# Gate projection of the second conv layer: row-half matmuls, PSUM bank layout, and the waits around them

A Trainium2 kernel in raw Bass, reviewed for correctness before it was run.

## The reference

~~~python
import numpy as np
import jax
import jax.numpy as jnp
def _softmax(x, axis=-1):
    return jax.nn.softmax(x, axis=axis)
def _gelu(x):
    return jax.nn.gelu(x, approximate=True)
def _silu(x):
    return jax.nn.silu(x)
def _sigmoid(x):
    return jax.nn.sigmoid(x)
def _layernorm(x, axis=-1, eps=1e-05):
    m = jnp.mean(x, axis=axis, keepdims=True)
    v = jnp.var(x, axis=axis, keepdims=True)
    return (x - m) / jnp.sqrt(v + eps)
def _scatter_add(tgt, idx, src, axis=0):
    return tgt.at[idx].add(src)
def _segment_sum(src, seg, n):
    return jax.ops.segment_sum(src, seg, n)
kernel_name = 'mk_metaformer_d2_conv_nhwc128_r4_13f1d5'
def setup_inputs(seed: int=0):
    np.random.seed(seed)
    _w = jnp.asarray
    def _rec_inputs():
        import jax
        import jax.numpy as jnp
        _gk = jax.random.key(seed)
        x = -0.000125 + 0.9999 * jax.random.normal(jax.random.fold_in(_gk, 1), (1, 128, 128, 32), jnp.float32)
        return x
    x = _rec_inputs()
    def _L0_conv_setup():
        import jax, jax.numpy as jnp
        import numpy as np
        EPS = 1e-05
        def _layernorm(x, w, b):
            mu = jnp.mean(x, axis=-1, keepdims=True)
            var = jnp.mean(jnp.square(x - mu), axis=-1, keepdims=True)
            return (x - mu) * jax.lax.rsqrt(var + EPS) * w + b
        key = jax.random.key(seed)
        ks = jax.random.split(key, 8)
        B, N, D = (1, 128, 32)
        x = jax.random.normal(ks[0], (B, N, N, D), dtype=jnp.float32)
        mask = jnp.round(jax.random.uniform(ks[1], (B, N, N), dtype=jnp.float32) * 0.6 + 0.4)
        ln1_w = jnp.ones((D,), jnp.float32)
        ln1_b = jnp.zeros((D,), jnp.float32)
        ln2_w = jnp.ones((D // 2,), jnp.float32)
        ln2_b = jnp.zeros((D // 2,), jnp.float32)
        sd = 1.0 / np.sqrt(D)
        pi_w = jax.random.normal(ks[2], (D, D), jnp.float32) * sd
        pi_b = jnp.zeros((D,), jnp.float32)
        gi_w = jax.random.normal(ks[3], (D, D), jnp.float32) * sd
        gi_b = jnp.ones((D,), jnp.float32)
        sd2 = 1.0 / np.sqrt(D // 2)
        po_w = jax.random.normal(ks[4], (D // 2, D), jnp.float32) * sd2
        po_b = jnp.zeros((D,), jnp.float32)
        go_w = jax.random.normal(ks[5], (D // 2, D), jnp.float32) * sd2
        go_b = jnp.ones((D,), jnp.float32)
        return {'x': x, 'mask': mask, 'ln1_w': ln1_w, 'ln1_b': ln1_b, 'pi_w': pi_w, 'pi_b': pi_b, 'gi_w': gi_w, 'gi_b': gi_b, 'ln2_w': ln2_w, 'ln2_b': ln2_b, 'po_w': po_w, 'po_b': po_b, 'go_w': go_w, 'go_b': go_b}
    _L0_conv_all = _L0_conv_setup()
    _L0_conv_in = {k: v for k, v in _L0_conv_all.items() if k in ('mask', 'ln1_w', 'ln1_b', 'pi_w', 'pi_b', 'gi_w', 'gi_b', 'ln2_w', 'ln2_b', 'po_w', 'po_b', 'go_w', 'go_b')}
    del _L0_conv_all
    def _L0_ffn_setup():
        import jax, jax.numpy as jnp
        import numpy as np
        BN_EPS = 1e-05
        key = jax.random.key(seed)
        k1, k2, k3 = jax.random.split(key, 3)
        B, T, I, H = (16, 512, 32, 32)
        x = jax.random.normal(k1, (B, T, I), dtype=jnp.float32)
        W = jax.random.normal(k2, (H, I), dtype=jnp.float32) * (1.0 / np.sqrt(I))
        V = jnp.linalg.qr(jax.random.normal(k3, (H, H), dtype=jnp.float32))[0]
        gamma = jnp.ones((H,), dtype=jnp.float32)
        beta = jnp.zeros((H,), dtype=jnp.float32)
        return {'x': x, 'W': W, 'V': V, 'gamma': gamma, 'beta': beta}
    _L0_ffn_all = _L0_ffn_setup()
    _L0_ffn_in = {k: v for k, v in _L0_ffn_all.items() if k in ('W', 'V', 'gamma', 'beta')}
    del _L0_ffn_all
    def _L1_conv_setup():
        import jax, jax.numpy as jnp
        import numpy as np
        EPS = 1e-05
        def _layer_norm(x, w, b):
            mu = jnp.mean(x, axis=-1, keepdims=True)
            var = jnp.var(x, axis=-1, keepdims=True)
            return (x - mu) * jax.lax.rsqrt(var + EPS) * w + b
        key = jax.random.key(seed)
        ks = jax.random.split(key, 8)
        B, N, CZ, CH = (1, 128, 32, 32)
        s = 0.02
        return {'z': jax.random.normal(ks[0], (B, N, N, CZ), dtype=jnp.float32), 'mask': jnp.ones((B, N, N), dtype=jnp.float32), 'ln_in_w': jnp.ones((CZ,), jnp.float32), 'ln_in_b': jnp.zeros((CZ,), jnp.float32), 'w_ap': jax.random.normal(ks[1], (CZ, CH), jnp.float32) * s, 'b_ap': jnp.zeros((CH,), jnp.float32), 'w_ag': jax.random.normal(ks[2], (CZ, CH), jnp.float32) * s, 'b_ag': jnp.ones((CH,), jnp.float32), 'w_bp': jax.random.normal(ks[3], (CZ, CH), jnp.float32) * s, 'b_bp': jnp.zeros((CH,), jnp.float32), 'w_bg': jax.random.normal(ks[4], (CZ, CH), jnp.float32) * s, 'b_bg': jnp.ones((CH,), jnp.float32), 'ln_out_w': jnp.ones((CH,), jnp.float32), 'ln_out_b': jnp.zeros((CH,), jnp.float32), 'w_z': jax.random.normal(ks[5], (CH, CZ), jnp.float32) * s, 'b_z': jnp.zeros((CZ,), jnp.float32), 'w_g': jax.random.normal(ks[6], (CZ, CZ), jnp.float32) * s, 'b_g': jnp.ones((CZ,), jnp.float32)}
    _L1_conv_all = _L1_conv_setup()
    _L1_conv_in = {k: v for k, v in _L1_conv_all.items() if k in ('mask', 'ln_in_w', 'ln_in_b', 'w_ap', 'b_ap', 'w_ag', 'b_ag', 'w_bp', 'b_bp', 'w_bg', 'b_bg', 'ln_out_w', 'ln_out_b', 'w_z', 'b_z', 'w_g', 'b_g')}
    del _L1_conv_all
    def _L1_ffn_setup():
        import jax, jax.numpy as jnp
        import numpy as np
        B, N, D, C, E, K = (8, 2048, 32, 32, 8, 2)
        key = jax.random.key(seed)
        k0, k1, k2 = jax.random.split(key, 3)
        x = jax.random.normal(k0, (B, N, D), dtype=jnp.float32)
        router_w = jax.random.normal(k1, (D, E), dtype=jnp.float32) * 0.05
        router_b = jnp.zeros((E,), dtype=jnp.float32)
        expert_w = jax.random.normal(k2, (E, D, C), dtype=jnp.float32) * (1.0 / np.sqrt(D))
        expert_b = jnp.zeros((E, C), dtype=jnp.float32)
        return {'x': x, 'router_w': router_w, 'router_b': router_b, 'expert_w': expert_w, 'expert_b': expert_b}
    _L1_ffn_all = _L1_ffn_setup()
    _L1_ffn_in = {k: v for k, v in _L1_ffn_all.items() if k in ('router_w', 'router_b', 'expert_w', 'expert_b')}
    del _L1_ffn_all
    return {'x': x, 'L0_conv_mask': _L0_conv_in['mask'], 'L0_conv_ln1_w': _L0_conv_in['ln1_w'], 'L0_conv_ln1_b': _L0_conv_in['ln1_b'], 'L0_conv_pi_w': _L0_conv_in['pi_w'], 'L0_conv_pi_b': _L0_conv_in['pi_b'], 'L0_conv_gi_w': _L0_conv_in['gi_w'], 'L0_conv_gi_b': _L0_conv_in['gi_b'], 'L0_conv_ln2_w': _L0_conv_in['ln2_w'], 'L0_conv_ln2_b': _L0_conv_in['ln2_b'], 'L0_conv_po_w': _L0_conv_in['po_w'], 'L0_conv_po_b': _L0_conv_in['po_b'], 'L0_conv_go_w': _L0_conv_in['go_w'], 'L0_conv_go_b': _L0_conv_in['go_b'], 'L0_ffn_W': _L0_ffn_in['W'], 'L0_ffn_V': _L0_ffn_in['V'], 'L0_ffn_gamma': _L0_ffn_in['gamma'], 'L0_ffn_beta': _L0_ffn_in['beta'], 'L1_conv_mask': _L1_conv_in['mask'], 'L1_conv_ln_in_w': _L1_conv_in['ln_in_w'], 'L1_conv_ln_in_b': _L1_conv_in['ln_in_b'], 'L1_conv_w_ap': _L1_conv_in['w_ap'], 'L1_conv_b_ap': _L1_conv_in['b_ap'], 'L1_conv_w_ag': _L1_conv_in['w_ag'], 'L1_conv_b_ag': _L1_conv_in['b_ag'], 'L1_conv_w_bp': _L1_conv_in['w_bp'], 'L1_conv_b_bp': _L1_conv_in['b_bp'], 'L1_conv_w_bg': _L1_conv_in['w_bg'], 'L1_conv_b_bg': _L1_conv_in['b_bg'], 'L1_conv_ln_out_w': _L1_conv_in['ln_out_w'], 'L1_conv_ln_out_b': _L1_conv_in['ln_out_b'], 'L1_conv_w_z': _L1_conv_in['w_z'], 'L1_conv_b_z': _L1_conv_in['b_z'], 'L1_conv_w_g': _L1_conv_in['w_g'], 'L1_conv_b_g': _L1_conv_in['b_g'], 'L1_ffn_router_w': _L1_ffn_in['router_w'], 'L1_ffn_router_b': _L1_ffn_in['router_b'], 'L1_ffn_expert_w': _L1_ffn_in['expert_w'], 'L1_ffn_expert_b': _L1_ffn_in['expert_b']}
def reference(x, L0_conv_mask, L0_conv_ln1_w, L0_conv_ln1_b, L0_conv_pi_w, L0_conv_pi_b, L0_conv_gi_w, L0_conv_gi_b, L0_conv_ln2_w, L0_conv_ln2_b, L0_conv_po_w, L0_conv_po_b, L0_conv_go_w, L0_conv_go_b, L0_ffn_W, L0_ffn_V, L0_ffn_gamma, L0_ffn_beta, L1_conv_mask, L1_conv_ln_in_w, L1_conv_ln_in_b, L1_conv_w_ap, L1_conv_b_ap, L1_conv_w_ag, L1_conv_b_ag, L1_conv_w_bp, L1_conv_b_bp, L1_conv_w_bg, L1_conv_b_bg, L1_conv_ln_out_w, L1_conv_ln_out_b, L1_conv_w_z, L1_conv_b_z, L1_conv_w_g, L1_conv_b_g, L1_ffn_router_w, L1_ffn_router_b, L1_ffn_expert_w, L1_ffn_expert_b):
    import jax
    import jax.numpy as jnp
    def _L0_conv_ref(x, mask, ln1_w, ln1_b, pi_w, pi_b, gi_w, gi_b, ln2_w, ln2_b, po_w, po_b, go_w, go_b):
        import jax, jax.numpy as jnp
        import numpy as np
        EPS = 1e-05
        def _layernorm(x, w, b):
            mu = jnp.mean(x, axis=-1, keepdims=True)
            var = jnp.mean(jnp.square(x - mu), axis=-1, keepdims=True)
            return (x - mu) * jax.lax.rsqrt(var + EPS) * w + b
        h = _layernorm(x, ln1_w, ln1_b)
        pi_out = h @ pi_w + pi_b
        gi_logits = h @ gi_w + gi_b
        g = pi_out * jax.nn.sigmoid(gi_logits) * mask[..., None]
        a1, b1, a2, b2 = jnp.split(g, 4, axis=-1)
        x1 = jnp.einsum('bikd,bjkd->bijd', a1, b1)
        x2 = jnp.einsum('bkid,bkjd->bijd', a2, b2)
        t = jnp.concatenate([x1, x2], axis=-1)
        t = _layernorm(t, ln2_w, ln2_b)
        po_out = t @ po_w + po_b
        go_logits = t @ go_w + go_b
        return po_out * jax.nn.sigmoid(go_logits) * mask[..., None]
    def _L0_ffn_ref(x, W, V, gamma, beta):
        import jax, jax.numpy as jnp
        import numpy as np
        BN_EPS = 1e-05
        B, T, H = (x.shape[0], x.shape[1], W.shape[0])
        Wx = jnp.einsum('bti,hi->bth', x, W)
        flat = Wx.reshape(B * T, H)
        mean = jnp.mean(flat, axis=0)
        var = jnp.var(flat, axis=0)
        Wx = ((flat - mean) * jax.lax.rsqrt(var + BN_EPS) * gamma + beta).reshape(B, T, H)
        Vt = V.T
        def step(yt, wx_t):
            yt = jax.nn.sigmoid(wx_t + yt @ Vt)
            return (yt, yt)
        y0 = jnp.zeros((B, H), dtype=Wx.dtype)
        _, ys = jax.lax.scan(step, y0, jnp.swapaxes(Wx, 0, 1))
        return jnp.swapaxes(ys, 0, 1)
    def _L1_conv_ref(z, mask, ln_in_w, ln_in_b, w_ap, b_ap, w_ag, b_ag, w_bp, b_bp, w_bg, b_bg, ln_out_w, ln_out_b, w_z, b_z, w_g, b_g):
        import jax, jax.numpy as jnp
        import numpy as np
        EPS = 1e-05
        def _layer_norm(x, w, b):
            mu = jnp.mean(x, axis=-1, keepdims=True)
            var = jnp.var(x, axis=-1, keepdims=True)
            return (x - mu) * jax.lax.rsqrt(var + EPS) * w + b
        m = mask[..., None]
        zn = _layer_norm(z, ln_in_w, ln_in_b)
        a = m * jax.nn.sigmoid(zn @ w_ag + b_ag) * (zn @ w_ap + b_ap)
        b = m * jax.nn.sigmoid(zn @ w_bg + b_bg) * (zn @ w_bp + b_bp)
        p = jnp.einsum('bikc,bjkc->bijc', a, b)
        x = _layer_norm(p, ln_out_w, ln_out_b) @ w_z + b_z
        g = jax.nn.sigmoid(zn @ w_g + b_g)
        return x * g
    def _L1_ffn_ref(x, router_w, router_b, expert_w, expert_b):
        import jax, jax.numpy as jnp
        import numpy as np
        B, N, D, C, E, K = (8, 2048, 32, 32, 8, 2)
        router_probs = jax.nn.softmax(x @ router_w + router_b, axis=-1)
        top_p, top_i = jax.lax.top_k(router_probs, K)
        top_p = top_p / jnp.sum(top_p, axis=-1, keepdims=True)
        expert_out = jnp.einsum('bnd,edc->bnec', x, expert_w) + expert_b
        gathered = jnp.take_along_axis(expert_out, top_i[..., None], axis=2)
        return jnp.einsum('bnk,bnkc->bnc', top_p, gathered)
    def _gn(v, G=32, eps=1e-05):
        B_, H_, W_, C_ = v.shape
        g = v.reshape(B_, H_, W_, G, C_ // G)
        m = jnp.mean(g, axis=(1, 2, 4), keepdims=True)
        s = jnp.var(g, axis=(1, 2, 4), keepdims=True)
        return ((g - m) / jnp.sqrt(s + eps)).reshape(v.shape)
    def _ln_c(v, eps=1e-06):
        m = jnp.mean(v, axis=-1, keepdims=True)
        s = jnp.var(v, axis=-1, keepdims=True)
        return (v - m) / jnp.sqrt(s + eps)
    def _ln_t(v, eps=1e-05):
        m = jnp.mean(v, axis=-1, keepdims=True)
        s = jnp.var(v, axis=-1, keepdims=True)
        return (v - m) / jnp.sqrt(s + eps)
    def _to_tokens(v):
        B_, H_, W_, C_ = v.shape
        return v.reshape(B_, H_ * W_, C_)
    def _from_tokens(t, like):
        return t.reshape(like.shape)
    x = x + _L0_conv_ref(_ln_c(x), L0_conv_mask, L0_conv_ln1_w, L0_conv_ln1_b, L0_conv_pi_w, L0_conv_pi_b, L0_conv_gi_w, L0_conv_gi_b, L0_conv_ln2_w, L0_conv_ln2_b, L0_conv_po_w, L0_conv_po_b, L0_conv_go_w, L0_conv_go_b)
    t = _to_tokens(x)
    t = t + _L0_ffn_ref(_ln_t(t), L0_ffn_W, L0_ffn_V, L0_ffn_gamma, L0_ffn_beta)
    x = _from_tokens(t, x)
    x = x + _L1_conv_ref(_ln_c(x), L1_conv_mask, L1_conv_ln_in_w, L1_conv_ln_in_b, L1_conv_w_ap, L1_conv_b_ap, L1_conv_w_ag, L1_conv_b_ag, L1_conv_w_bp, L1_conv_b_bp, L1_conv_w_bg, L1_conv_b_bg, L1_conv_ln_out_w, L1_conv_ln_out_b, L1_conv_w_z, L1_conv_b_z, L1_conv_w_g, L1_conv_b_g)
    t = _to_tokens(x)
    t = t + _L1_ffn_ref(_ln_t(t), L1_ffn_router_w, L1_ffn_router_b, L1_ffn_expert_w, L1_ffn_expert_b)
    x = _from_tokens(t, x)
    return x
_drawn_inputs = setup_inputs
def setup_inputs(seed=0):
    import zlib
    import numpy as np
    out = dict(_drawn_inputs(seed))
    spreads = {'L0_conv_ln1_w': (1.0, 0.2),
     'L0_conv_ln1_b': (0.0, 0.1),
     'L0_conv_pi_b': (0.0, 0.1),
     'L0_conv_gi_b': (1.0, 0.2),
     'L0_conv_ln2_w': (1.0, 0.2),
     'L0_conv_ln2_b': (0.0, 0.1),
     'L0_conv_po_b': (0.0, 0.1),
     'L0_conv_go_b': (1.0, 0.2),
     'L0_ffn_gamma': (1.0, 0.2),
     'L0_ffn_beta': (0.0, 0.1),
     'L1_conv_ln_in_w': (1.0, 0.6),
     'L1_conv_ln_in_b': (0.0, 0.1),
     'L1_conv_b_ap': (0.0, 0.1),
     'L1_conv_b_ag': (1.0, 0.6),
     'L1_conv_b_bp': (0.0, 0.1),
     'L1_conv_b_bg': (1.0, 0.6),
     'L1_conv_ln_out_w': (1.0, 0.2),
     'L1_conv_ln_out_b': (0.0, 0.1),
     'L1_conv_b_z': (0.0, 0.1),
     'L1_conv_b_g': (1.0, 0.6),
     'L1_ffn_router_b': (0.0, 0.1),
     'L1_ffn_expert_b': (0.0, 0.1)}
    factors = {'L1_conv_w_ag': 4.686, 'L1_conv_w_bg': 5.508, 'L1_conv_w_g': 3.034}
    for name, (base, spread) in spreads.items():
        noise = np.random.default_rng([zlib.crc32(name.encode()), seed]).standard_normal(out[name].shape)
        drawn = base * np.exp(spread * noise) if base else spread * noise
        out[name] = jnp.asarray(drawn.astype(out[name].dtype))
    for name, factor in factors.items():
        out[name] = (out[name] * factor).astype(out[name].dtype)
    return out
~~~

## The kernel before

This version passed the check below.

Parts that the change does not touch are left out, as marked.

~~~python
from contextlib import ExitStack
import concourse.bass as bass
from concourse import mybir
ALU = mybir.AluOpType
ACT = mybir.ActivationFunctionType
AX = mybir.AxisListType
F32 = mybir.dt.float32
BF16 = mybir.dt.bfloat16
I32 = mybir.dt.int32
P = 128
C = 32
D2 = C // 2
S = P // C
TILES = P // S
HALF = P // 2
GROUP = 4
GROUPS = TILES // GROUP
BANK = 512
EXPERTS = 8
CHUNK = 16
NCHUNKS = P * P // CHUNK
FIRST = 4
SWEPT = CHUNK - FIRST
EPS_LN = 1e-5
EPS_C = 1e-6
STEPS = 14
PICKED = 2
LOGIT_BANKS = (2, 3, 6, 7)
FOUND = ((0, 2), (0, 3), (1, 2), (2, 2), (3, 2), (1, 3), (2, 3), (3, 3))
RANKED = ((0, 2), (1, 2), (0, 3), (2, 2), (1, 3), (2, 3))
K3 = 3 * S * EXPERTS
Z_BANKS = (6, 7, 2, 3, 4, 5)
PAIRS = (0, 4, 6)
LOWEST = -3.0e38
SAME = 2.0 ** -22
ROOT = float(0x5F3759DF)
CUBIC = 0.375
RAW = {"A": (0, 64), "C": (64, 192), "G": (192, 224), "Z": (224, 256), "R": (256, 264),
       "W": (264, 296), "V": (296, 328), "gamma": (328, 329), "beta": (329, 330)}
NRAW = 330
RAW_O = (264, 328)
NROW = 328
LN_OF = {"A": 0, "C": 1, "G": 1, "Z": 2, "R": None}
def build(nc, a, out):
    ctx = ExitStack()
    with ctx:
        def sb(name, shape, dt=F32):
            return ctx.enter_context(nc.sbuf_tensor(name, shape, dt))
        def sem(name):
            return ctx.enter_context(nc.semaphore(name))
# ... lines 51 to 151 left out
        ps = ctx.enter_context(nc.psum_tensor("ps", [P, 8 * BANK], F32))
# ... lines 153 to 250 left out
        QUARTERS = 4
        QT = P // QUARTERS
        HALVES = 2
        HT = P // HALVES
# ... lines 255 to 425 left out
        def x2_q(q):
            return x2[:, :, :].rearrange("p (s q t) c -> p q s t c", q=QUARTERS, t=GROUP)[:, q, :, :, :]
        def in_parts(t, st, q):
            v = t.rearrange("p (S h q t) n -> p h q S t n", S=S, h=2, t=GROUP)
            return v[:, st, bass.ds(q, 1), :, :, :].rearrange("p a S t n -> p (a S) t n")
# ... lines 431 to 573 left out
        def _(sp):
# ... lines 575 to 607 left out
            sp.wait_ge(stored, 16 * GROUPS)
        def split_rows(eng, chained, lo, hi):
            c = slice(lo, hi)
            chained(eng, eng.tensor_copy(b_hi[:, c], b_full[:, c]))
# ... lines 612 to 627 left out
        def _(pool):
# ... lines 629 to 661 left out
            def mask_gated(pj, msk, chans, per):
                def f(g, s, early):
# ... lines 664 to 666 left out
                    for h in range(per):
# ... lines 668 to 670 left out
                        v = v[:, bass.ds(per * g + h, 1), :, :].rearrange("p a o k -> p (a o) k")
                        pool.tensor_tensor(v, v, m.to_broadcast([P, chans, n]), ALU.mult).then_inc(pj.masked, 1)
                return f
            def ln_weights(lo, hi, n):
                pool.tensor_copy(lhs_b[0:C, n, :], lnv[:, 2 * n + 1:2 * n + 2].to_broadcast([C, P]))
                pool.tensor_tensor(raw_s[:, lo:hi], raw[0:C, lo:hi],
# ... lines 677 to 687 left out
            pool.tensor_copy(lhs_b[0:D2, 3, :], lnv[0:D2, 7:8].to_broadcast([D2, P]))
            pool.tensor_tensor(raw_os[:, :], raw_o[0:D2, :], lnv[0:D2, 6:7].to_broadcast([D2, 2 * C]), ALU.mult)
            ln_weights(64, 224, 1)
            ln_weights(224, 256, 2)
# ... lines 692 to 721 left out
            for h in range(2):
                block_diag(pool, w_c[:, h, :, :], rep_w[:, 64 + 64 * h:128 + 64 * h], blk4, S, 2 * C)
            block_diag(pool, w_g[:, :, :], rep_w[:, 192:224], blk4, S, C)
            block_diag(pool, w_z[:, :, :], rep_w[:, 224:256], blk4, S, C)
            block_diag(pool, w_r[:, :, :], rep_w[:, 256:264], blk4, S, EXPERTS)
            pool.drain().then_inc(rest_built, 1)
            then(pool, pool.tensor_scalar(mid128[:, :].rearrange("p (s c) -> p s c", s=S),
                                          blk4[:, :].unsqueeze(2).to_broadcast([P, S, C]), -1.0 / C, None, ALU.mult))
            pool.tensor_tensor(mid128[:, :], mid128[:, :], ident[:, :], ALU.add).then_inc(mid_built, 1)
            then(pool, pool.tensor_copy(ident_b[:, :], ident[:, :]))
            for k in range(3):
                rs = slice(C * k, C * k + C)
                then(pool, pool.tensor_copy(pick[rs, :, :, :].rearrange("p s h (e d) -> p (s h e) d", d=C),
                                            ident[rs, rs].unsqueeze(2).to_broadcast([C, C, C])))
            then(pool, pool.tensor_tensor(slot8[:, :], eighth[:, 0:S], eighth[:, S:2 * S], ALU.add))
            then(pool, pool.tensor_tensor(slot8[:, :], slot8[:, :], eighth[:, 2 * S:3 * S], ALU.add))
# ... lines 738 to 743 left out
            for k in range(3):
                pool.tensor_tensor(e_bias[0:K3, k, :, :], e_part[0:K3, k, :].unsqueeze(1).to_broadcast([K3, S, C]),
                                   slot8[0:K3, :].unsqueeze(2).to_broadcast([K3, S, C]), ALU.mult)
            pool.drain().then_inc(e_built, 1)
            pool.wait_ge(ld_mc, 16)
# ... lines 749 to 765 left out
            def gate_bias(g):
                v = out_gate[:, 16 * g:16 * g + 16, :]
                b = b_full[:, RAW["Z"][0]:RAW["Z"][1]].unsqueeze(1).to_broadcast([P, 16, C])
                t = xn[:, g % 2, :, :].rearrange("p a b -> p (a b)").rearrange("p (t c) -> p t c", c=C)
                pool.tensor_tensor(t, v, b, ALU.mult).then_inc(z_bias, 1)
# ... lines 771 to 775 left out
            pool.wait_ge(p_c.turned, GROUPS)
            pool.wait_ge(gate_kept, GROUPS)
            gate_bias(0)
            for g in range(GROUPS):
# ... lines 780 to 786 left out
            def scale_d(p):
                pool.wait_ge(n_d.done, p + 1)
                lo, hi = n_d.pieces[p]
                for g in range(lo // 16, hi // 16):
                    scale_group(pool, p_d, C, x2_flat)(g, g % 2, g < 2)
            for p in range(len(n_d.pieces)):
                scale_d(p)
            def eight(q):
                return slice(8 * q, 8 * q + 8)
            def tiles(t, q):
                return t[:, QT * EXPERTS * q:QT * EXPERTS * (q + 1)].rearrange("p (u n) -> p u n", u=8)
# ... lines 798 to 810 left out
            def each(m, q):
                return bcast(quarter(red[:, m, :], q), EXPERTS)
            ranks = rank[:, :].unsqueeze(1).to_broadcast([P, QT, EXPERTS])
            def ranked(dst, t, m, q):
                then(pool, pool.tensor_tensor(of(t, q), of(t, q), each(m, q), ALU.subtract))
# ... lines 816 to 853 left out
        def sweep_pe(pe, stepped, state, base, first=False, begun=None, after=None):
            def summed(st, k, b):
                return bank(2 + 2 * st + b)[:, 0:P]
            def step(k, b):
                for st in range(2):
                    pe.matmul(summed(st, k, b), w_bs[:, :], flat(x_cm, CHUNK * st + k), start=True,
                              stop=False, skip_group_check=True)
                for st in range(2):
                    pe.wait_ge(state[st], base + k)
                    pe.matmul(summed(st, k, b), v_t[:, :], flat(y_cm, CHUNK * st + k - 1), start=False,
                              stop=True, skip_group_check=True).then_inc(stepped[st], 1)
            begin = FIRST + 1 if first else 1
            if not first:
                last = y_cm[:, 2 * CHUNK - 1, :]
                for st in range(2):
                    pe.matmul(summed(st, 0, 0), w_bs[:, :], x_cm[:, CHUNK * st, :], start=True, stop=False,
                              skip_group_check=True)
                if begun:
                    begun()
                pe.matmul(summed(0, 0, 0), v_next[:, :], last, start=False, stop=False, skip_group_check=True)
                pe.matmul(summed(0, 0, 0)[:, 1:P], v_wrap[:, :], last[:, 0:P - 1], start=False, stop=True,
                          skip_group_check=True).then_inc(stepped[0], 1)
                pe.matmul(summed(1, 0, 0), v_t[:, :], y_cm[:, CHUNK - 1, :], start=False, stop=True,
                          skip_group_check=True).then_inc(stepped[1], 1)
            if after:
                for k in range(1, CHUNK):
# ... lines 880 to 887 left out
        def sweep_act(act, stepped, state, base, first=0, kept=None, looped=False):
            def step(k, b):
                for st in range(2):
                    act.wait_ge(stepped[st], base + k + 1)
                    act.activation(flat(y_cm, k + CHUNK * st), bank(2 + 2 * st + b)[:, 0:P],
                                   ACT.Sigmoid, bias=bn[:, 9:10]).then_inc(state[st], 1)
            if looped:
                with act.Fori(0, CHUNK // 2) as it:
# ... lines 896 to 906 left out
        def _(pe):
            def repeat(dst, src, lhs, signal=None):
                ins = pe.matmul(dst, lhs, src, start=True, stop=True, skip_group_check=True)
                if signal:
                    ins.then_inc(signal, 1)
# ... lines 912 to 917 left out
            def idle_products(b, n):
                for _ in range(n):
                    pe.matmul(bank(b).rearrange("p (k o) -> p k o", o=P), ones_h[:, :],
                              ones_b[:, :].unsqueeze(1).to_broadcast([P, GROUP, P]), start=True, stop=True,
                              skip_group_check=True)
            def bias_into(b, key, start=True):
                lo, hi = RAW[key]
                r = rows[:, lo:hi]
                n = hi - lo
                k = BANK // n
                pe.matmul(b.rearrange("p (k o) -> p k o", k=k), ones_h[:, :],
                          r.unsqueeze(1).to_broadcast([P, k, n]), start=True, stop=False,
                          skip_group_check=True)
            def bias_halves(banks, key):
                lo, hi = RAW_O if key == "O" else RAW[key]
                n = hi - lo
                for r in range(2):
                    rs = slice(HALF * r, HALF * r + HALF)
                    w = n // 2
                    k = BANK // n
                    v = rows[rs, lo:hi].rearrange("p (h o) -> p h o", h=2).unsqueeze(2)
                    v = v.to_broadcast([HALF, 2, k, w])
                    d = banks[r].rearrange("p (h s o) -> p h s o", h=2, s=k)
                    pe.matmul(d, ones_b[rs, :], v, start=True, stop=False, skip_group_check=True)
            def project_a(g, s, early):
                pe.wait_ge(p_a.copied, g + 1)
# ... lines 944 to 946 left out
                for t in range(GROUP):
                    for r in range(2):
                        rs = slice(HALF * r, HALF * r + HALF)
                        d = bank(2 + 2 * s + r).rearrange("p (h t n) -> p h t n", h=2, t=GROUP)[:, :, t, :]
                        ins = pe.matmul(d, xt[rs, s, t, :],
                                        w_a[rs, :, 2 * r:2 * r + 2, :].rearrange("p h s c -> p h (s c)"),
                                        start=False, stop=(t == GROUP - 1), skip_group_check=True)
                ins.then_inc(p_a.projected, 1)
            pe.wait_ge(rows_built, 1)
# ... lines 956 to 962 left out
            for key in ("C", "G", "Z", "R"):
                lo, hi = RAW[key]
                ln = LN_OF[key]
                repeat(bank(0)[:, lo - 64:hi - 64], raw[:, lo:hi], lhs_b[:, 4 if ln is None else ln, :],
                       w_repeated if key == "R" else None)
            idle_products(1, 5)
# ... lines 969 to 975 left out
            for d in range(8):
                b = bank(6 + d // 4)
                ins = pe.matmul(b[:, (d % 4) * P:(d % 4 + 1) * P], gated[:, 16 + d, :], gated[:, 24 + d, :],
                                start=True, stop=True, skip_group_check=True)
            ins.then_inc(e_prod, 1)
            pe.wait_ge(e_copy_a, 2)
            pe.wait_ge(e_copy_v, 2)
            for d in range(8):
                b = bank(4 + d // 4)
                ins = pe.matmul(b[:, (d % 4) * P:(d % 4 + 1) * P], gated_t[:, d, :], gated_t[:, 8 + d, :],
                                start=True, stop=True, skip_group_check=True)
            ins.then_inc(e_prod, 1)
            pe.wait_ge(o_built, 1)
            def project_o(g, s, early):
# ... lines 990 to 996 left out
                for t in range(2):
                    for r in range(2):
                        rs = slice(HALF * r, HALF * r + HALF)
                        d = bank(2 + 2 * s + r).rearrange("p (h t n) -> p h t n", h=2, t=2)[:, :, t, :]
                        ins = pe.matmul(d, xt[rs, s, t, :],
                                        w_o[rs, :, S * r:S * r + S, :].rearrange("p h s c -> p h (s c)"),
                                        start=False, stop=(t == 1), skip_group_check=True)
                ins.then_inc(p_o.projected, 1)
            pe.wait_ge(n_o.summing, 1)
# ... lines 1006 to 1023 left out
            for st in range(2):
                pe.matmul(bank(2 + 2 * st)[:, 0:P], w_bt[:, :], x_cm[:, CHUNK * st + FIRST, :], start=True,
                          stop=True, skip_group_check=True).then_inc(s_step[st], 1)
            idle_products(1, 3)
            pe.wait_ge(bn_dve, 1)
# ... lines 1029 to 1039 left out
                    pe.wait_ge(s_state[st], SWEPT)
            sweep_pe(pe, s_step, s_state, -FIRST, True)
            def turn_y(q, st):
                to = bank(6 * (q % 2) + st).rearrange("p (S t c) -> p t S c", S=S, c=C)
                for t in range(GROUP):
                    ins = pe.transpose(to[:, t, :, :], y_cm[:, CHUNK * st + GROUP * q + t, :], ident[:, :])
                return ins
            def turn_quarter(q):
                if q >= 2:
                    pe.wait_ge(y_added, q - 1)
                turn_y(q, 0)
                turn_y(q, 1).then_inc(y_turn, 1)
            sweep_pe(pe, s_step, s_state, SWEPT, begun=first_swept,
                     after={GROUP * (q + 1): lambda q=q: turn_quarter(q) for q in range(QUARTERS - 1)})
            for st in range(2):
                pe.wait_ge(s_state[st], SWEPT + CHUNK)
            pe.wait_ge(y_added, QUARTERS - 2)
            turn_y(QUARTERS - 1, 0)
            pe.wait_ge(ends_kept, 2)
            pe.transpose(bank(2)[0:1, 0:P], dmax[:, :], ident[:, :]).then_inc(flag_turned, 1)
            turn_y(QUARTERS - 1, 1).then_inc(y_turn, 1)
            idle_products(3, 5)
            pe.wait_ge(flag_set, 1)
            again = pe.value_load(flag_i[0:1, 0:1], min_val=0, max_val=1)
            with pe.If(again > 0):
                with pe.Fori(0, NCHUNKS - 1) as n:
                    pe.wait_ge(ends_again, n + 1)
                    sweep_pe(pe, r_step, r_state, n * CHUNK)
                for st in range(2):
                    pe.wait_ge(r_state[st], (NCHUNKS - 1) * CHUNK)
                pe.wait_ge(y_added, QUARTERS)
                with pe.Fori(0, QUARTERS) as q:
                    pe.wait_ge(again_staged, q + 1)
                    for st in range(2):
                        to = bank(st).rearrange("p (S t c) -> p t S c", S=S, c=C)
                        for t in range(GROUP):
                            ins = pe.transpose(to[:, t, :, :], xt[:, st, t, :], ident[:, :])
                    ins.then_inc(y_again, 1)
                pe.wait_ge(again_scaled, 2)
            pe.wait_ge(rest_built, 1)
            pe.wait_ge(y_added, QUARTERS - 1)
            def project_c(g, s, early):
                pe.wait_ge(p_c.copied, g + 1)
                if g == 0:
                    pe.wait_ge(y_added, QUARTERS)
                bias_into(bank(6 + s), "G")
                gv = bank(6 + s).rearrange("p (h r t n) -> p h t r n", h=2, r=2, t=2)
                for t in range(GROUP):
                    ins = pe.matmul(gv[:, t // 2, t % 2, :, :], xt[:, s, t, :],
                                    w_g[:, :, :].rearrange("p (r s) c -> p r (s c)", r=2), start=False,
                                    stop=(t == 3), skip_group_check=True)
                ins.then_inc(gate_ready, 1)
                for h in range(2):
                    if not (early and s == 0):
                        pe.wait_ge(p_c.used, 2 * g + h - 1)
                    bias_halves((bank(2 + 2 * h), bank(3 + 2 * h)), "C")
                    for t in range(2):
                        for r in range(2):
                            rs = slice(HALF * r, HALF * r + HALF)
                            d = bank(2 + 2 * h + r).rearrange("p (h t n) -> p h t n", h=2, t=2)[:, :, t, :]
                            ins = pe.matmul(d, xt[rs, s, 2 * h + t, :],
                                            w_c[rs, :, 2 * r:2 * r + 2, :].rearrange("p h s c -> p h (s c)"),
                                            start=False, stop=(t == 1), skip_group_check=True)
                    ins.then_inc(halves, 1)
            groups_held(pe, turn_group(pe, p_c), project_c)
            pe.wait_ge(gate_kept, GROUPS - 1)
            pe.wait_ge(p_c.masked, 1)
            pe.transpose(bank(6)[:, 0:P], mask_e[:, :], ident[:, :]).then_inc(mask_turned, 1)
            idle_products(0, 10)
            pe.wait_ge(p_c.masked, 2 * GROUPS)
            def c_products(q):
                b = bank(4 + q % 2)
                pe.wait_ge(f_copy_a, q + 1)
                pe.wait_ge(f_copy_v, q + 1)
                if q >= 2:
                    pe.wait_ge(f_kept, q - 1)
                for t in range(4):
                    ins = pe.matmul(b[:, t * P:(t + 1) * P], gated_t[:, 4 * q + t, :],
                                    gated_t[:, C + 4 * q + t, :], start=True, stop=True, skip_group_check=True)
                ins.then_inc(f_prod, 1)
            for q in range(8):
                if q >= 2:
                    pe.wait_ge(f_copy_a, q - 1)
                    pe.wait_ge(f_copy_v, q - 1)
                for t in range(4):
                    pe.transpose(bank(q % 2)[:, t * P:(t + 1) * P], gated[:, 4 * q + t, :], ident[:, :])
                for t in range(4):
                    ins = pe.transpose(bank(2 + q % 2)[:, t * P:(t + 1) * P], gated[:, C + 4 * q + t, :],
                                       ident[:, :])
                ins.then_inc(f_turn, 1)
                if q:
                    c_products(q - 1)
            c_products(7)
            def turn_z(g):
                if g >= 2:
                    pe.wait_ge(p_z.copied, g - 1)
                for t in range(GROUP):
                    u = GROUP * g + t
                    ins = pe.transpose(bank(g % 2)[:, t * P:(t + 1) * P], prod[:, P * u:P * u + P], ident[:, :])
                ins.then_inc(p_z.turned, 1)
            def project_z(g):
                pe.wait_ge(p_z.copied, g + 1)
                slots = len(Z_BANKS)
                if g >= slots:
                    pe.wait_ge(p_z.used, g - slots + 1)
                for t in range(GROUP):
                    ins = pe.matmul(bank(Z_BANKS[g % slots])[:, t * P:(t + 1) * P], xt[:, g % 2, t, :],
                                    w_z[:, :, :].rearrange("p s c -> p (s c)"), start=True, stop=True,
                                    skip_group_check=True)
                ins.then_inc(p_z.projected, 1)
            pe.wait_ge(gate_kept, GROUPS)
            pe.wait_ge(f_kept, 8)
            turn_z(0)
# ... lines 1153 to 1158 left out
            def bias_r(q):
                lo, hi = RAW["R"]
                pe.matmul(bank(LOGIT_BANKS[q])[:, 0:QT * EXPERTS].rearrange("p (k o) -> p k o", o=EXPERTS),
                          ones_h[:, :], rows[:, lo:hi].unsqueeze(1).to_broadcast([P, QT, EXPERTS]), start=True,
                          stop=False, skip_group_check=True)
            for q in range(QUARTERS):
                bias_r(q)
            def router(g):
                pe.wait_ge(p_d.copied, g + 1)
                for t in range(GROUP):
# ... lines 1169 to 1171 left out
                    ins = pe.matmul(bank(LOGIT_BANKS[u // 8])[:, at:at + n], xd[:, u, :],
                                    w_r[:, :, :].rearrange("p s e -> p (s e)"), start=False, stop=True,
                                    skip_group_check=True)
                if g % 2 == 1:
                    ins.then_inc(d_logits, 1)
# ... lines 1177 to 1186 left out
            def spread_w(G, s):
# ... lines 1188 to 1196 left out
                for h in range(2):
                    ins = pe.matmul(bank(PAIRS[u % 3] + h), pick[0:K3, s, h, :],
                                    w_t[:, GROUP * P * G:GROUP * P * (G + 1)], start=True, stop=True,
                                    skip_group_check=True)
                ins.then_inc(w_spread, 1)
            def bias_e(G):
# ... lines 1203 to 1207 left out
                for k in range(3):
                    pe.matmul(bank(2), e_bias[0:K3, k, :, :].rearrange("p s c -> p (s c)"),
                              w_t[:, GROUP * P * G:GROUP * P * (G + 1)], start=(k == 0), stop=False,
                              skip_group_check=True)
            def project_e(G):
                pe.wait_ge(weighed, 4 * G + 4)
                for h in range(2):
                    for s in range(S):
                        ins = pe.matmul(bank(2)[C * s:C * s + C, :], w_xm[:, h, :],
                                        xw(4 * G + s)[:, h, :], start=False, stop=(h == 1), skip_group_check=True)
                ins.then_inc(p_d.projected, 1)
            def turn_back(G):
# ... lines 1220 to 1229 left out
            pe.matmul(bank(4)[:, 0:2 * C], mid128[:, :], w_x[:, :, :].rearrange("p h c -> p (h c)"), start=True,
                      stop=True, skip_group_check=True).then_inc(x_mid, 1)
            for g in range(GROUPS):
                turn(g, g % 2, g < 2)
# ... lines 1234 to 1253 left out
        def _(act):
            for dst, src in weights_a()[:3]:
                act.dma_start(dst, src).then_inc(ld_a, 16)
            def gates_a(g, s, early):
# ... lines 1258 to 1261 left out
                act.activation(sg[:, s, :].rearrange("p (r n) -> p r n", r=2), v,
                               ACT.Sigmoid).then_inc(p_a.gates, 1)
            def gates_o(g, s, early):
                act.wait_ge(p_o.projected, g + 1)
# ... lines 1266 to 1268 left out
                act.activation(sg[:, s, :].rearrange("p (t r n) -> p r t n", t=2, r=2), v,
                               ACT.Sigmoid).then_inc(p_o.gates, 1)
            def x_loaded(p):
                act.wait_ge(ld_x[p], 16)
# ... lines 1273 to 1293 left out
                act.wait_ge(p_o.added, 2 * (q + 1))
            fused_act(act, n_o, pair_t, pair_ready, copy_group(act, p_o, 2), gates_o,
                      after={5: lambda: take_square(act, n_b, x, 0, x_summed),
                             7: lambda: take_square(act, n_b, x, 1, x_summed)})
            def keep_wv():
                act.wait_ge(wv_turned, 1)
                act.activation(w_bt[:, :], bank(6)[:, 0:P], ACT.Copy)
                act.activation(v_t[:, :], bank(6)[:, P:2 * P], ACT.Copy)
                act.activation(v_next[:, C:P], bank(6)[:, P:2 * P - C], ACT.Copy)
                act.activation(v_wrap[P - C:P, 0:C], bank(6)[P - C:P, 2 * P - C:2 * P],
                               ACT.Copy).then_inc(wv_kept, 1)
            for q in range(2, QUARTERS):
                take_square(act, n_b, x, q, x_summed)
            keep_wv()
            def copy_b(g, s, early):
                act.wait_ge(p_b.turned, g + 1)
                v = x_cm.rearrange("p (g t) i -> p g (t i)", t=GROUP)[:, bass.ds(g, 1), :]
                act.activation(v.rearrange("p a n -> p (a n)"), bank(s), ACT.Copy).then_inc(p_b.copied, 1)
            groups_straight(act, copy_b, nothing)
            act.wait_ge(bn_done, 1)
            for st in range(2):
                act.wait_ge(s_step[st], 1)
                act.activation(y_cm[:, CHUNK * st + FIRST, :], bank(2 + 2 * st)[:, 0:P], ACT.Sigmoid,
                               bias=bn[:, 9:10], scale=bn[:, 8:9]).then_inc(s_state[st], 1)
            sweep_act(act, s_step, s_state, -FIRST, FIRST + 1)
            sweep_act(act, s_step, s_state, SWEPT, kept=lambda: act.wait_ge(ends_kept, 1))
            def square_late(q):
                act.wait_ge(y_added, q + 1)
                o, v = square_of(q)
                act.activation(o, v, ACT.Square).then_inc(c_squared, 1)
            square_late(2)
            act.wait_ge(flag_set, 1)
            again = act.value_load(flag_i[0:1, 0:1], min_val=0, max_val=1)
            with act.If(again > 0):
                with act.Fori(0, NCHUNKS - 1) as n:
                    act.wait_ge(ends_again, n + 1)
                    sweep_act(act, r_step, r_state, n * CHUNK, looped=True)
            def copy_c(g, s, early):
                act.wait_ge(p_c.turned, g + 1)
                if not early:
                    act.wait_ge(halves, 2 * g - 2)
                act.activation(xt[:, s, :, :].rearrange("p a b -> p (a b)"), bank(s),
                               ACT.Copy).then_inc(p_c.copied, 1)
            def gates_c(g, s, early):
                act.wait_ge(gate_ready, g + 1)
                v = in_parts(out_gate, s, g // 2).rearrange("p S t c -> p S (t c)")
                act.activation(v, bank(6 + s).rearrange("p (S n) -> p S n", S=S), ACT.Sigmoid)\
                   .then_inc(gate_kept, 1)
                for h in range(2):
                    act.wait_ge(halves, 2 * g + h + 1)
                    if not (early and s == 0):
                        act.wait_ge(p_c.used, 2 * g + h - 1)
                    v = bank(2 + 2 * h, 2).rearrange("p (r h n) -> p r h n", h=2, n=2 * P)[:, :, 0, :]
                    act.activation(sg[:, h, :].rearrange("p (r n) -> p r n", n=2 * P), v,
                                   ACT.Sigmoid).then_inc(p_c.gates, 1)
            groups_held_copies(act, copy_c, gates_c, begun=lambda: square_late(3))
            act.wait_ge(mask_turned, 1)
            act.activation(mask_t[:, :], bank(6)[:, 0:P], ACT.Copy).then_inc(mask_kept, 1)
            def keep(q):
                act.wait_ge(f_prod, q + 1)
                act.activation(prod_t[:, :, 4 * q:4 * q + 4],
                               bank(4 + q % 2).rearrange("p (c j) -> p j c", j=P), ACT.Copy).then_inc(f_kept, 1)
            def square_pair(n):
                act.wait_ge(f_kept, 2 * n + 2)
                v = squares[:, :].rearrange("p (j c) -> p j c", c=C)
                act.activation(v[:, :, 8 * n:8 * n + 8], prod_t[:, :, 8 * n:8 * n + 8],
                               ACT.Square).then_inc(f_squared, 1)
            for q in range(8):
                act.wait_ge(f_turn, q + 1)
                act.activation(gated_t[:, 4 * q:4 * q + 4, :].rearrange("p a b -> p (a b)"), bank(q % 2),
                               ACT.Copy).then_inc(f_copy_a, 1)
                if q:
                    keep(q - 1)
                if q in (2, 4, 6):
                    square_pair(q // 2 - 1)
            keep(7)
            square_pair(3)
            def z_summed(p):
                act.wait_ge(p_z.added, 2 * (p + 1))
            for g in range(GROUPS):
                copy_group(act, p_z)(g, g % 2, g < 2)
            for q in range(2):
                take_square(act, n_d, x2, q, z_summed)
            def copy_d(g, s, early):
                act.wait_ge(p_d.turned, g + 1)
                v = xd.rearrange("p (g t) i -> p g (t i)", t=GROUP)[:, bass.ds(g, 1), :]
                act.activation(v.rearrange("p a n -> p (a n)"), bank(s), ACT.Copy).then_inc(p_d.copied, 1)
            def weigh_pair(q):
                if q < PICKED:
                    act.wait_ge(chosen, STEPS * q + 7)
                else:
                    act.wait_ge(most_found, found_at(q, 2))
                act.activation(quarter(red[:, 4, :], q), quarter(red[:, 2, :], q), ACT.Sigmoid)
                act.activation(quarter(red[:, 5, :], q), quarter(red[:, 2, :], q), ACT.Sigmoid,
                               scale=-1.0).then_inc(d_second, 1)
            def keep_logits(q):
# ... lines 1390 to 1392 left out
            def cast_weights(q, k):
                part = slice(QT * EXPERTS * q, QT * EXPERTS * (q + 1))
                if k:
                    act.wait_ge(w_left, cast_at(q, 0))
# ... lines 1397 to 1453 left out
        def _(dve):
            dve.memset(ones_b[:, :], 1.0)
            dve.memset(ones_h[HALF:P, :], 0.0)
            dve.memset(v_next[:, :], 0.0)
            dve.memset(v_wrap[:, :], 0.0)
            dve.memset(lhs_b[0:C, 4, :], 0.0)
            dve.memset(lhs_b[C:C + 1, :, :], 1.0)
            dve.memset(ones_h[0:HALF, :], 1.0)
            chain(dve, dve.memset(lhs_b[0:D2 + 1, 3, :], 1.0))
            def ln_weights(lo, hi, n):
                dve.tensor_copy(lhs_b[0:C, n, :], lnv[:, 2 * n + 1:2 * n + 2].to_broadcast([C, P]))
                return dve.tensor_scalar(raw_s[:, lo:hi], raw[0:C, lo:hi], lnv[:, 2 * n:2 * n + 1], None,
                                         ALU.mult)
            def x_ready(p):
# ... lines 1468 to 1519 left out
            def scale_b(g, s, early):
# ... lines 1521 to 1526 left out
                dve.tensor_tensor(xn[:, s, :, :].rearrange("p t (s c) -> p s t c", s=S), src,
                                  r.unsqueeze(3).to_broadcast([P, S, GROUP, C]), ALU.mult)\
                   .then_inc(p_b.scaled, 1)
            def stats_b(g, s, early):
# ... lines 1531 to 1590 left out
            with dve.If(again > 0):
# ... lines 1592 to 1599 left out
                with dve.Fori(0, QUARTERS) as q:
                    v = y_cm.rearrange("p (h q t) i -> p q h (t i)", h=2, t=GROUP)[:, bass.ds(q, 1), :, :]
                    dve.tensor_copy(xt[:, :, :, :].rearrange("p h t i -> p h (t i)"),
                                    v.rearrange("p a h n -> p (a h) n")).then_inc(again_staged, 1)
                    add_y(q, 0, y_again, again_added)
# ... lines 1605 to 1650 left out
            for q in range(8):
                dve.wait_ge(f_turn, q + 1)
                dve.tensor_tensor(gated_t[:, C + 4 * q:C + 4 * q + 4, :],
                                  bank(2 + q % 2).rearrange("p (a b) -> p a b", b=P),
                                  mask_t[:, :].unsqueeze(1).to_broadcast([P, 4, P]), ALU.mult).then_inc(f_copy_v, 1)
                if q in (2, 4, 6):
                    part_sum(q // 2 - 1)
# ... lines 1658 to 1664 left out
            def scale_gate(m):
                v = out_gate[:, 32 * m:32 * m + 32, :]
                dve.tensor_tensor(v, v, bcast(rstd[:, 32 * m:32 * m + 32], C), ALU.mult).then_inc(z_gate, 1)
            def gate_z(g):
                dve.wait_ge(z_gate, g // 2 + 1)
                dve.wait_ge(p_z.projected, g + 1)
                if g >= 2:
                    dve.wait_ge(p_z.added, g - 1)
                v = out_gate[:, 16 * g:16 * g + 16, :].rearrange("p t c -> p (t c)")
                dve.tensor_tensor(sg[:, g % 2, :], bank(Z_BANKS[g % len(Z_BANKS)]), v,
                                  ALU.mult).then_inc(p_z.used, 1)
# ... lines 1676 to 1693 left out
            def choose(q, n):
# ... lines 1695 to 1700 left out
                logits = bank(LOGIT_BANKS[q])[:, 0:QT * EXPERTS].rearrange("p (j e) -> p j e", e=EXPERTS)
                ranks = rank[:, :].unsqueeze(1).to_broadcast([P, QT, EXPERTS])
                if n == 0:
                    dve.wait_ge(d_logits, q + 1)
# ... lines 1705 to 1737 left out
            def weigh(u):
# ... lines 1739 to 1742 left out
                dve.tensor_tensor(xw(u), bank(PAIRS[u % 3], 2).rearrange("p (h n) -> p h n", h=2),
                                  xr(u).unsqueeze(1).to_broadcast([P, 2, BANK]), ALU.mult).then_inc(weighed, 1)
            def add_experts(G):
                dve.wait_ge(q_turned, G + 1)
# ... lines 1747 to 1769 left out
_INS = ["x", "L0_conv_mask", "L0_conv_ln1_w", "L0_conv_ln1_b", "L0_conv_pi_w", "L0_conv_pi_b", "L0_conv_gi_w",
# ... lines 1771 to 1776 left out
def kernel(**inputs):
# ... lines 1778 to 1783 left out
    for name in _INS:
        v = _np.ascontiguousarray(inputs[name])
        arrays[f"in_{name}_dram"] = v
        args[name] = nc.dram_tensor(f"in_{name}_dram", v.shape, _mybir.dt.from_np(v.dtype),
                                    kind="ExternalInput").ap()
    out = nc.dram_tensor("out_0_dram", (1, P, P, C), _mybir.dt.float32, kind="ExternalOutput").ap()
# ... lines 1790 to 1793 left out
~~~

## The change

The output-gate projection in `project_c` multiplied a full 128-row block-diagonal `w_g`, three quarters of whose products are zeros. The new version splits each product into two 64-row halves, as the neighbouring `w_c` projection already does. Half `r` goes to bank `6 + r`, so the two halves can run side by side in the array. Both banks now belong to one group at a time, so the PE waits for the previous group's sigmoid before refilling them, and `gates_c` reads both banks in one activation.

~~~diff
--- before.py
+++ after.py
@@ -1081,14 +1081,22 @@
             def project_c(g, s, early):
                 pe.wait_ge(p_c.copied, g + 1)
                 if g == 0:
                     pe.wait_ge(y_added, QUARTERS)
-                bias_into(bank(6 + s), "G")
-                gv = bank(6 + s).rearrange("p (h r t n) -> p h t r n", h=2, r=2, t=2)
+                if g:
+                    pe.wait_ge(gate_kept, g)
+                lo, hi = RAW["G"]
+                for r in range(2):
+                    rs = slice(HALF * r, HALF * r + HALF)
+                    pe.matmul(bank(6 + r)[:, 0:2 * P].rearrange("p (k o) -> p k o", o=C), ones_b[rs, :],
+                              rows[rs, lo:hi].unsqueeze(1).to_broadcast([HALF, 2 * GROUP, C]), start=True,
+                              stop=False, skip_group_check=True)
                 for t in range(GROUP):
-                    ins = pe.matmul(gv[:, t // 2, t % 2, :, :], xt[:, s, t, :],
-                                    w_g[:, :, :].rearrange("p (r s) c -> p r (s c)", r=2), start=False,
-                                    stop=(t == 3), skip_group_check=True)
+                    for r in range(2):
+                        rs = slice(HALF * r, HALF * r + HALF)
+                        ins = pe.matmul(bank(6 + r)[:, HALF * t:HALF * t + HALF], xt[rs, s, t, :],
+                                        w_g[rs, 2 * r:2 * r + 2, :].rearrange("p s c -> p (s c)"), start=False,
+                                        stop=(t == GROUP - 1), skip_group_check=True)
                 ins.then_inc(gate_ready, 1)
                 for h in range(2):
                     if not (early and s == 0):
                         pe.wait_ge(p_c.used, 2 * g + h - 1)
@@ -1101,9 +1109,9 @@
                                             w_c[rs, :, 2 * r:2 * r + 2, :].rearrange("p h s c -> p h (s c)"),
                                             start=False, stop=(t == 1), skip_group_check=True)
                     ins.then_inc(halves, 1)
             groups_held(pe, turn_group(pe, p_c), project_c)
-            pe.wait_ge(gate_kept, GROUPS - 1)
+            pe.wait_ge(gate_kept, GROUPS)
             pe.wait_ge(p_c.masked, 1)
             pe.transpose(bank(6)[:, 0:P], mask_e[:, :], ident[:, :]).then_inc(mask_turned, 1)
             idle_products(0, 10)
             pe.wait_ge(p_c.masked, 2 * GROUPS)
@@ -1335,11 +1343,11 @@
                 act.activation(xt[:, s, :, :].rearrange("p a b -> p (a b)"), bank(s),
                                ACT.Copy).then_inc(p_c.copied, 1)
             def gates_c(g, s, early):
                 act.wait_ge(gate_ready, g + 1)
-                v = in_parts(out_gate, s, g // 2).rearrange("p S t c -> p S (t c)")
-                act.activation(v, bank(6 + s).rearrange("p (S n) -> p S n", S=S), ACT.Sigmoid)\
-                   .then_inc(gate_kept, 1)
+                v = in_parts(out_gate, s, g // 2).rearrange("p (h r) t c -> p r h (t c)", r=2)
+                act.activation(v, bank(6, 2).rearrange("p (r a h n) -> p r a h n", r=2, a=2, h=2)[:, :, 0, :, :],
+                               ACT.Sigmoid).then_inc(gate_kept, 1)
                 for h in range(2):
                     act.wait_ge(halves, 2 * g + h + 1)
                     if not (early and s == 0):
                         act.wait_ge(p_c.used, 2 * g + h - 1)
~~~

## The check

The check is the build for the chip, then a run in the instruction-level simulator with its race detector on. The run must end, and the outputs must be finite and agree with the reference within bounds. The ways it can end:

A. it passes
B. a data race: two accesses to the same memory (SBUF, PSUM or DRAM) that nothing orders, a PSUM bank conflict among them
C. a semaphore race: a wait that different increments can meet, or an increment or clear that is not ordered with a wait and can change what the wait sees
D. deadlock or hang: instructions wait on each other for ever, whether the build finds the cycle, the simulator stops, or the run times out
E. NaN or inf turns up in an output or on the way
F. wrong values: finite, but they differ from the reference by more than the check allows
G. a read of memory that was never written or still holds another tile's data, or an access out of bounds
H. the build refuses the kernel: no space, an operand or instruction that the hardware rules do not allow, or a check of the builder such as low-precision accumulation
I. the chip stops the program with an error

## The review, before the run

**Banks 6 and 7, PE write against ACT read.** Before, group g used bank `6 + s`; now every group uses both banks. ACT reads group g-1 in the activation that increments `gate_kept`. The PE refills only after `if g: pe.wait_ge(gate_kept, g)`. One increment per group makes the count g exactly when group g-1 has been read, so the order holds for g = 1..7.

For g = 0, the earlier users of banks 6 and 7 are the odd quarters of `turn_y`. `pe.wait_ge(y_added, QUARTERS)` comes first and covers both banks.

After the loop, the mask transpose into bank 6 would have been unsafe with `GROUPS - 1`, because group 7 now also uses bank 6. The change raises that wait to `GROUPS`. Z and router work come later still.

**Deadlock from the new wait.** `project_c(g)` already waited for `p_c.used >= 2*g - 1` at h = 0. That needs group g-1's first half consumed, hence its `p_c.gates`, hence the gate activation ahead of it in ACT order. The new wait therefore asks for nothing that was not already needed inside the same call. It only moves ahead of `gate_ready` g+1. The visible waiter on that count is `gates_c(g)`, which follows `gates_c(g-1)` on ACT. No cycle appears, even though the bodies of `groups_held` and `groups_held_copies` are not shown.

**Two row tiles at once.** The Trainium skill's PSUM page says different row tiles must not write one bank at the same time. Here r = 0 writes only bank 6 and r = 1 only bank 7, biases included. The increment sits on the last matmul (t = 3, r = 1), and matmuls finish in program order. The `halves` code relies on the same pattern.

**Accumulation bits.** The bias matmul has `start=True` and covers `[:, 0:2 * P]`: 8 × 32 = 256 columns. The four products cover 64t..64t+63, the same 256 columns, with `start=False`. By the PSUM page of the Trainium skill, a first matmul clears the whole bank's bits, and no other group is open in either bank. Columns 256..511 are stale but never read, because the reader takes `a = 0`. Later users open with `start=True` or a transpose.

**Layout.** The old column was (t//2)·256 + r·128 + (t%2)·64 + n, read as S = 2(t//2) + r with inner index (t%2)·64 + n. The new column in bank r is 64t + n = (t//2)·128 + (t%2)·64 + n. The read view is [P, r, h, 128] with h = t//2. The output `"p (h r) t c -> p r h (t c)"` gives S = 2h + r with the same inner index. Shapes are [128, 2, 2, 128] on both sides.

**Weights.** Rows 64r..64r+63 hold slots 2r and 2r+1. `w_g` is block diagonal, so only columns 2r:2r+2 are nonzero there. K = 64 loses nothing, and each product is [128, 64].

**Bias rows.** The old code used `ones_h`, which sums only rows 0..63. The new code needs rows 64..127 of the G columns to carry the bias again. `bias_halves` relies on this for columns A, C and O, and `split_rows` takes a plain column range. The zeroed lower half of `ones_h` also suggests that both halves are filled. The body of `split_rows` is hidden, so this place deserves the least trust. An unfilled half would give wrong values.

**Smaller points.**
- `xt` reuse is guarded by `halves`, which follows the gate matmuls.
- `out_gate` readers still wait for all eight `gate_kept` counts.
- `if g:` needs a Python integer or a truthy value; `if g == 0` stood there already.
- A two-bank ACT read is already used for `bank(2 + 2 * h, 2)`.
- Summation loses only zero terms, so numerics are unchanged.

Chances: A 92%, B 2%, C 0.5%, D 1%, E 0.5%, F 2%, G 0.5%, H 1%, I 0.5%.

Forecast: A.

## The result

The version passed the check. It also gave the right result on a Trainium2 chip.

## An earlier try

An earlier version of this change failed with a data race:

~~~text
PsumBankConflict: PSUM bank conflict (core 0): PE WRITE(ps) and the earlier Activation READ(ps) both use PSUM bank 6, partitions 0-31, and nothing orders them: the earlier instruction is Activation instruction #154 and engine PE is only synchronized with Activation instructions through #153. Two engines may not access one 2048-byte PSUM bank within the same 32-partition quadrant at the same time, reads included and whether or not their bytes overlap (here partitions 0-127 on Activation and 0-127 on PE): the bank is one single-ported RAM per partition and the hardware does not arbitrate. On trn2 the NEFF runs to completion and NRT reports TRAINIUM_NC_ERROR_TYPE_PSUM_COLLISION (NRT_EXEC_COMPLETED_WITH_ERR, code 1004), a colliding read can return corrupted data and a colliding Activation or DVE write is mostly dropped; measured for every pairing of a PE write, an Activation read or write and a DVE read or write in one block, clean across quadrants and across banks. Order the two with a semaphore wait, or put them on different banks. (neuron-cc's scheduler fences such pairs, in a pass concourse does not run; Tile serializes the accesses to each PSUM bank.)
[cut]
~~~

From that version to this one:

~~~diff
--- before.py
+++ after.py
@@ -1104,19 +1104,19 @@
                     for t in range(2):
                         for r in range(2):
                             rs = slice(HALF * r, HALF * r + HALF)
                             d = bank(2 + 2 * h + r).rearrange("p (h t n) -> p h t n", h=2, t=2)[:, :, t, :]
                             ins = pe.matmul(d, xt[rs, s, 2 * h + t, :],
                                             w_c[rs, :, 2 * r:2 * r + 2, :].rearrange("p h s c -> p h (s c)"),
                                             start=False, stop=(t == 1), skip_group_check=True)
                     ins.then_inc(halves, 1)
             groups_held(pe, turn_group(pe, p_c), project_c)
-            pe.wait_ge(gate_kept, GROUPS - 1)
+            pe.wait_ge(gate_kept, GROUPS)
             pe.wait_ge(p_c.masked, 1)
             pe.transpose(bank(6)[:, 0:P], mask_e[:, :], ident[:, :]).then_inc(mask_turned, 1)
             idle_products(0, 10)
             pe.wait_ge(p_c.masked, 2 * GROUPS)
             def c_products(q):
                 b = bank(4 + q % 2)
                 pe.wait_ge(f_copy_a, q + 1)
                 pe.wait_ge(f_copy_v, q + 1)
                 if q >= 2:
~~~

## Which parts matter

Each of these was run through the same check:

- the change without its part at lines 1085 to 1090 (from `bias_into(bank(6 + s), "G")`) of the kernel before: failed with a data race ("PsumBankConflict: PSUM bank conflict (core 0): PE WRITE(ps) and the earlier Activation READ(ps) both use PSUM bank 7, partitions 0-31, and nothing orders them: the earlier instruction is Activation instruction #127 and engine PE is only synchronized with Activation instructions through #125. Two engines may not access one 2048-byte PSUM bank within the same 32-partition quadrant at the same time, reads included and whether or not their bytes overlap (here partitions 0-127 on Activation and 0-127 on PE): the bank is one single-ported RAM per partition and")
- the change without its part at lines 1105 to 1105 (from `pe.wait_ge(gate_kept, GROUPS - 1)`) of the kernel before: failed with a data race ("PsumBankConflict: PSUM bank conflict (core 0): PE WRITE(ps) and the earlier Activation READ(ps) both use PSUM bank 6, partitions 0-31, and nothing orders them: the earlier instruction is Activation instruction #154 and engine PE is only synchronized with Activation instructions through #153. Two engines may not access one 2048-byte PSUM bank within the same 32-partition quadrant at the same time, reads included and whether or not their bytes overlap (here partitions 0-127 on Activation and 0-127 on PE): the bank is one single-ported RAM per partition and")
- the change without its part at lines 1339 to 1341 (from `v = in_parts(out_gate, s, g // 2).rearrange("p S t c -> p S (t c)")`) of the kernel before: gave wrong values ("output 0 (1, 128, 128, 32): relative error 5.208e-02 (under 2e-2 is asked for); farthest at (0, 46, 55, 28): 1.6100199222564697 for -0.8183914422988892")

## Why

**The wait after the loop.** `GROUPS` is 8. The old code put group g's gates in `bank(6 + s)`. With seven counts of `gate_kept`, groups 0 to 6 had been read. If s alternates as g % 2, group 7's gates lay in bank 7, so bank 6 was free for the mask transpose. Now every group fills both banks and `gates_c` reads `bank(6, 2)`, so group 7's activation reads bank 6 as well. `pe.wait_ge(gate_kept, GROUPS)` covers it. The earlier try and the run with this part left out kept `GROUPS - 1`. Both stopped with the same conflict on bank 6: "the earlier instruction is Activation instruction #154 and engine PE is only synchronized with Activation instructions through #153". By the counts, the only gate read that seven increments leave open is group 7's. The next wait, `pe.wait_ge(p_c.masked, 1)`, did not close the gap.

**Refilling inside the loop.** `if g: pe.wait_ge(gate_kept, g)` stands before the bias matmuls. ACT increments `gate_kept` once per group, so g counts mean that group g-1 has been read. The run without lines 1085 to 1090 put back the old gate code in `project_c` against the new two-bank read, and failed with a conflict on bank 7. It shows that the waits left in place do not order a PE refill behind a read of both banks. It does not isolate the new wait, because layout and bias went back too. Dropping only the wait was not run.

**Writer and reader layout.** In bank 6 + r the PE writes slots 2r and 2r + 1 at columns 64t to 64t + 63. The reader's view is `(r a h n)` with a = 0, so h = t // 2 and n covers 128 columns. The output view `"p (h r) t c -> p r h (t c)"` gives index 2h + r on the S axis of `in_parts`, which is not the weight slot. With the old reader against the new writer, the values were wrong: "relative error 5.208e-02 (under 2e-2 is asked for)". That reader took one whole bank, 512 columns, of which the group's bias and products had written 256, and never saw the other bank. The numbers stayed finite, so only the comparison with the reference caught it.

**Bias and accumulation.** The bias matmul with `start=True` covers `[:, 0:2 * P]`, the same 256 columns that the four products then add to with `start=False`. It takes `ones_b[rs, :]`. Using `ones_h` for r = 1 would have lost the bias, since `dve.memset(ones_h[HALF:P, :], 0.0)` zeroes those rows; not run. That each half of `rows` carries the G bias is not visible in the code shown; the pass on simulator and chip supports it.

**Half-height products.** `w_g` is block diagonal, so rows 64r to 64r + 63 feed only slots 2r and 2r + 1, and K = 64 loses nothing. Each r writes its own bank. Sending both row halves to one bank would invite a collision between row tiles; not run.

**What the evidence leaves open.** No run shows whether the change is faster. The bodies of `groups_held` and `groups_held_copies` are left out, so the absence of a cycle rests on the passing run, backed by the visible waits.

## On a chip

This version also gave the right result on a Trainium2 chip, so the pass is not left to the simulator alone. The tool message says that the hardware does not arbitrate a shared bank and that the program runs to completion with error 1004, so the order between each gate read and the next PE write into banks 6 and 7 has to come from waits in the code, the two `gate_kept` waits among them. How often the chip was run is not shown.

## The review in hindsight

The forecast was right. The deciding step was to recount each bank's last reader after the layout changed: the mask transpose "would have been unsafe with `GROUPS - 1`, because group 7 now also uses bank 6". The earlier try and one left-out run failed exactly there.

The column arithmetic under "Layout" also held. The run with the old reader gave wrong values, so writer and reader had to change together, as worked out.

Two steps went further than the visible code. The deadlock paragraph derives `p_c.gates` from `p_c.used`, but the code that increments `p_c.used` is left out. The doubt about the lower half of `rows` was marked as such, and the pass speaks against it.

## What to carry to other kernels

When a change spreads one group's data over banks that used to alternate between groups, recount every wait that protects any of those banks, the waits after the loop included. A count of N - 1 that was exact for alternating banks is one short once the last group uses them all.

Change the writer's column order and the reader's view as a pair, and work the general index, every axis of it, through both. A mismatch here gave finite wrong values and no race report.
